# A change to a kernel

A Trainium2 kernel in raw Bass. Each change is traced through the code before it is run; then its result is given, and at the end why.

## The inputs

From the reference program:

~~~python
kernel_name = 'mk_adaln_d1_jaxref_r4_683526'
_drawn_inputs = setup_inputs
def setup_inputs(seed: int=0):
    np.random.seed(seed)
    _w = jnp.asarray
    def _L0_attn_setup():
        import jax, jax.numpy as jnp
        import numpy as np
        import math
        B, T, E = (1, 512, 256)
        H = 16
        D = E // H
        L = 64
        key = jax.random.key(seed)
        ks = jax.random.split(key, 7)
        s = lambda fan: 1.0 / math.sqrt(fan)
        return {'hidden_states': jax.random.normal(ks[0], (B, T, E), dtype=jnp.float32), 'Wq': jax.random.normal(ks[1], (E, E), dtype=jnp.float32) * s(E), 'Wk_down': jax.random.normal(ks[2], (L, E), dtype=jnp.float32) * s(E), 'Wv_down': jax.random.normal(ks[3], (L, E), dtype=jnp.float32) * s(E), 'q_to_latent': jax.random.normal(ks[4], (H, D, L), dtype=jnp.float32) * s(D), 'v_up': jax.random.normal(ks[5], (H, L, D), dtype=jnp.float32) * s(L), 'Wout': jax.random.normal(ks[6], (E, E), dtype=jnp.float32) * s(E)}
    _L0_attn_in = _L0_attn_setup()
    def _L0_ffn_setup():
        import jax, jax.numpy as jnp
        import numpy as np
        import math
        E = 16
        TOP_K = 2
        D = 256
        F = 1024
        SH = 512
        key = jax.random.key(seed)
        ks = jax.random.split(key, 10)
        s = lambda k, shape, fan: jax.random.normal(k, shape, jnp.float32) / np.sqrt(fan)
        return {'x': jax.random.normal(ks[0], (32, 64, D), jnp.float32), 'gate_w': s(ks[1], (E, D), D), 'up_w': s(ks[2], (E, F, D), D), 'up_b': s(ks[3], (E, F), D), 'gw': s(ks[4], (E, F, D), D), 'gb': s(ks[5], (E, F), D), 'down_w': s(ks[6], (E, D, F), F), 'down_b': s(ks[7], (E, D), F), 'sh_gate_w': s(ks[8], (SH, D), D), 'sh_up_w': s(ks[9], (SH, D), D), 'sh_down_w': s(jax.random.fold_in(key, 11), (D, SH), SH)}
    _L0_ffn_in = _L0_ffn_setup()
    _L0_c = _w((lambda *s: np.random.randn(*s).astype(np.float32) * 0.05)(8, 256))
    _L0_wmod = _w((lambda *s: np.random.randn(*s).astype(np.float32) * 0.05)(256, 6 * 256) * 256 ** (-0.5))
    _d = {'L0_attn_hidden_states': _L0_attn_in['hidden_states'], 'L0_attn_Wq': _L0_attn_in['Wq'], 'L0_attn_Wk_down': _L0_attn_in['Wk_down'], 'L0_attn_Wv_down': _L0_attn_in['Wv_down'], 'L0_attn_q_to_latent': _L0_attn_in['q_to_latent'], 'L0_attn_v_up': _L0_attn_in['v_up'], 'L0_attn_Wout': _L0_attn_in['Wout'], 'L0_ffn_gate_w': _L0_ffn_in['gate_w'], 'L0_ffn_up_w': _L0_ffn_in['up_w'], 'L0_ffn_up_b': _L0_ffn_in['up_b'], 'L0_ffn_gw': _L0_ffn_in['gw'], 'L0_ffn_gb': _L0_ffn_in['gb'], 'L0_ffn_down_w': _L0_ffn_in['down_w'], 'L0_ffn_down_b': _L0_ffn_in['down_b'], 'L0_ffn_sh_gate_w': _L0_ffn_in['sh_gate_w'], 'L0_ffn_sh_up_w': _L0_ffn_in['sh_up_w'], 'L0_ffn_sh_down_w': _L0_ffn_in['sh_down_w'], 'L0_c': _L0_c, 'L0_wmod': _L0_wmod}
    _x0 = _d['L0_attn_hidden_states']
    _d['L0_attn_hidden_states'] = jax.random.normal(jax.random.fold_in(jax.random.key(seed), 1), (8, 512, 256), dtype=_x0.dtype)
    del _x0
    return _d
def setup_inputs(seed=0):
    import zlib
    import numpy as np
    out = dict(_drawn_inputs(seed))
    spreads = {}
    factors = {'L0_ffn_up_b': 5.241, 'L0_ffn_gb': 5.091, 'L0_ffn_down_b': 6.25}
    for name, (base, spread) in spreads.items():
        noise = np.random.default_rng([zlib.crc32(name.encode()), seed]).standard_normal(out[name].shape)
        drawn = base * np.exp(spread * noise) if base else spread * noise
        out[name] = jnp.asarray(drawn.astype(out[name].dtype))
    for name, factor in factors.items():
        out[name] = (out[name] * factor).astype(out[name].dtype)
    return out
~~~

## The kernel

This version passes the check below. Parts that the changes do not touch are left out, as marked.

~~~python
from contextlib import ExitStack
import concourse.bass as bass
from concourse import mybir
ALU = mybir.AluOpType
ACT = mybir.ActivationFunctionType
F32 = mybir.dt.float32
F32R = mybir.dt.float32r
BF16 = mybir.dt.bfloat16
I32 = mybir.dt.int32
U32 = mybir.dt.uint32
NB = 8
T = 512
D = 256
NH = 16
DH = 16
NU = 16
NE = 16
F = 1024
SH = 512
CAP = 512
EPS = 1e-5
NEG = -1e30
ROW = D + NE + D
NP = 6
T_BIT = 1
T_SPREAD = T_BIT + 3
T_ZERO = T_BIT + 6
T_SEL = T_BIT + 31
T_TIE, T_POS, T_VAL, T_HOT, T_VAL1, T_VAL2, T_END = (T_SEL + i for i in (1, 3, 4, 5, 7, 8, 10))
N_TIE, N_POS, N_VAL, N_ALL = (T_SEL + i for i in (2, 3, 4, 7))
SPAN = {0: (0, 512), 1: (512, 384), 3: (896, 128), 2: (1024, 256)}
MSPAN = {3: (0, 512), 2: (512, 384), 0: (896, 128), 1: (1024, 256)}
BANK = {"sc": 0, "q0": 0, "k0": 1, "q1": 1, "k1": 0, "h2a": 0, "v0": 1, "v1": 1, "h2b": 0, "hTa": 0, "hTb": 0, "outa": 1,
        "outb": 0, "p0": 0, "p1": 1, "s2": 1, "h0": 0, "h1": 1, "s0": 1, "o0": 0, "o1": 1, "s1": 0}
ORDER = []
for _b in range(NB):
    for _m in range(4):
        ORDER.append(("glu", _b, _m))
# ... lines 39 to 48 stand in the diff
        return nc.dram_tensor(name, shape, dt).ap()
    def at(name, addr, shape, dt=F32):
        return nc.alloc_sbuf_tensor_at(name, shape, dt, offset=addr)
    held = ExitStack()
    def sem(name):
        return held.enter_context(nc.semaphore(name))
    def kn(src):
        return src.rearrange("(k p) n -> p k n", p=128)
    LB = held.enter_context(nc.psum_tensor("LB", [128, 1536], F32))
    MB = held.enter_context(nc.psum_tensor("MB", [128, 1536], F32))
    UB = held.enter_context(nc.psum_tensor("UB", [128, 512], F32))
    XB = held.enter_context(nc.psum_tensor("XB", [128, 512], F32))
    SPARE = (XB, UB)
    modD = dram("modD", [NB, 6, D])
    rdD = dram("rdD", [NU, 8, 512])
    hD = dram("hD", [NB, 128, 2, 2, 512])
    xD = dram("xD", [NB, 128, 4, D])
    tab = dram("tab", [NB * T, ROW])
    tabv = tab.rearrange("(b k p) r -> b p k r", k=4, p=128)
    outv = out.rearrange("b (k p) d -> b p k d", p=128)
    out2 = out.rearrange("b t d -> (b t) d")
    xv = x.rearrange("b (k p) d -> b p k d", p=128)
    wmv = wmod.rearrange("(k p) n -> p k n", p=128)
    C = at("C", 16512, [128, 512])
    ident, Gm, Lm, iotaf = C[:, 0:128], C[:, 128:256], C[:, 256:384], C[:, 384:512]
    LG = at("LG", 18560, [128, 512])
    ubT = at("ubT", 20608, [128, NE, 8])
    gbT = at("gbT", 21120, [128, NE, 8])
    W = {"wo": (at("woh", 21632, [128, 2, 256], F32R), at("wol", 23680, [128, 2, 256], F32R))}
    GPh, GPl = at("GPh", 25728, [128, 2, 240], F32R), at("GPl", 27648, [128, 2, 240], F32R)
    X = at("X", 29568, [128, 4, 4, D])
    HT = [at(f"HT{i}", 45952 + 2048 * i, [128, 512]) for i in range(2)]
    DN = [at(f"DN{i}", 50048 + 2048 * i, [128, 512]) for i in range(2)]
    D8 = [at(f"D8{i}", 54144 + 128 * i, [128, 32]) for i in range(2)]
    nf = at("nf", 54400, [128, 512])
# ... lines 84 to 127 left out
    S = at("S", 21888, [128, 512])
# ... lines 129 to 149 left out
    WG = [WG0, [at(f"WG1{p}", 91136 + 8192 * i, [128, 2, F], F32R) for i, p in enumerate("hl")]]
    WU = [WU0, [at(f"WU1{p}", 107520 + 8192 * i, [128, 2, F], F32R) for i, p in enumerate("hl")]]
# ... lines 152 to 166 left out
    shG, shU = [w[:, :, 0:SH] for w in WG[1]], [w[:, :, 0:SH] for w in WU[1]]
# ... lines 168 to 187 left out
    p_gate, p_up, p_down, p_top, p_idx, p_turn = (sem(n) for n in ("p_gate", "p_up", "p_down", "p_top", "p_idx", "p_turn"))
# ... lines 189 to 195 left out
    d_own = sem("d_own")
    d_warm = sem("d_warm")
    d_hf, d_cut, d_tb, d_eo, d_top, d_oh, d_idx, d_xt, d_spread, d_raw = (sem(n) for n in (
        "d_hf", "d_cut", "d_tb", "d_eo", "d_top", "d_oh", "d_idx", "d_xt", "d_spread", "d_raw"))
# ... lines 200 to 209 left out
    def n_glu(b, m):
        return 4 * b + m + 1
# ... lines 212 to 235 left out
    def xt_of(b):
        return XTb if b == 1 else XT[b % 2]
# ... lines 238 to 249 left out
    def sync_program(e):
# ... lines 251 to 380 left out
        def load_h(b):
            if b >= 2:
                e.wait_ge(p_up, n_glu(b - 2, 3))
# ... lines 384 to 407 left out
        for w, (kind, b, i) in enumerate(ORDER):
# ... lines 409 to 416 left out
            if w == W_TOPK:
                store_split(NB - 1)
            if kind == "glu" and i == 0 and 3 <= b < NB - 1:
# ... lines 420 to 436 left out
            if w == W_LOAD:
                e.wait_ge(p_up, n_glu(1, 3))
# ... lines 439 to 445 left out
        for x_ in range(NE - 1):
# ... lines 447 to 453 left out
    def tensor_program(e):
# ... lines 455 to 496 left out
        def h2T(b, c, name):
            e.wait_ge(g_h2, 2 * b + 2)
            ps = spare(name)
            for k in range(4):
                m = e.transpose(ps[:, k * 128:(k + 1) * 128], H2[:, k, c * 128:(c + 1) * 128], ident)
            m.then_inc(p_h2T, 1)
            free[BANK[name]] = (d_h2, 2 * b + c + 1)
        def scores(b, name):
            o = 112 - 16 * b
            e.wait_ge(d_h2, 2 * b + 2)
            ps = spare(name)
            terms3(ps[:], lambda k: GPh[:, k, o:o + 128], lambda k: GPl[:, k, o:o + 128],
                   lambda k: h2[:, 0, k, :], lambda k: h2[:, 1, k, :]).then_inc(p_sc, 1)
            free[BANK[name]] = (d_lg, b + 1)
# ... lines 511 to 546 left out
        def raw(r):
            m, w = r // 2, (shU if r % 2 else shG)
            cs = slice(128 * m, 128 * m + 128)
            if r == 0:
                e.wait_ge(c_xt[0], 16)
                e.wait_ge(d_mx, 3 * 8 * NU)
            if r < 2:
                e.wait_ge(d_cut, 2 * r + 2)
            else:
                e.wait_ge(d_raw, r - 1)
            ps = MB[:, 512 * (r % 2):512 * (r % 2) + 512]
            terms3(ps, lambda k: w[0][:, k, cs], lambda k: w[1][:, k, cs], lambda k: XT[0][:, 0, k, :],
                   lambda k: XT[0][:, 1, k, :]).then_inc(p_up if r % 2 else p_gate, 1)
# ... lines 560 to 623 left out
            if k in (0, 1):
                vproj(0, k, f"p{k}")
            if k in (2, 3):
                hT(1, k - 2, f"p{k - 2}")
            if k == 4:
                put_max(0, 0)
        for u in range(NU):
            b, odd = u // 2, u % 2
            new, new2, old, old2 = b + 1 < NB, b + 2 < NB, 1 <= b, 2 <= b
            for k in range(8):
                scored = main(u, k)
                next(scored)
                if u + 1 < NU:
                    maxima(u + 1, k, scored)
                for _ in scored:
                    pass
                if k == 0:
                    put_max(u, 1)
                if k == 4 and u + 1 < NU:
                    put_max(u + 1, 0)
                if k in (4, 5):
                    pv(u, 0, k - 4)
                if k in (0, 1) and u:
                    pv(u - 1, 1, k)
                if (u, k) == (1, 0):
                    e.wait_ge(g_w, 2)
                if not odd:
                    if k in (1, 2) and new:
                        qk(b + 1, 0, k - 1, ("q0", "k0")[k - 1])
                    if k == 3 and b >= 3:
                        scores(b - 3, "sc")
                    if k in (6, 7) and new:
                        qk(b + 1, 1, k - 6, ("q1", "k1")[k - 6])
                else:
                    if k == 1 and old2:
# ... lines 659 to 665 stand in the diff
                    if k in (5, 6) and new2:
                        hT(b + 2, k - 5, ("hTa", "hTb" if old else "p1")[k - 5])
                if u == NU - 2 and k in (1, 2, 5, 6, 7):
                    fill(4, "wo")
                if u == NU - 1:
                    if k == 3:
                        outproj(NB - 2, 0, "o0")
                        outproj(NB - 2, 1, "o1")
                    if k == 7:
# ... lines 675 to 680 stand in the diff
        h2T(NB - 2, 1, "h1")
        ticks = [0]
        def topk_step(t):
            if t == 0:
                e.wait_ge(d_top, 1)
                for k in range(4):
                    m = e.transpose(UB[:, k * 128:(k + 1) * 128], S[:, k * 128:(k + 1) * 128], ident)
                m.then_inc(p_top, 1)
            elif T_BIT <= t < T_SEL - 1:
                e.wait_ge(d_top, t + 1)
                e.matmul(XB[:, 0:1], Gm, cnt, start=True, stop=True).then_inc(p_top, 1)
            elif t == T_SEL:
                e.wait_ge(d_top, t + 1)
                e.matmul(XB[:, 1:2], Gm, cc, start=True, stop=True)
                e.matmul(XB[:, 2:3], Lm, PT[:, 511:512], start=True, stop=True).then_inc(p_top, 1)
            elif t == T_TIE + 1:
                e.wait_ge(d_top, N_TIE)
                e.matmul(XB[:, 3:4], Lm, PT[:, 511:512], start=True, stop=True).then_inc(p_top, 1)
            elif t == T_POS:
                e.wait_ge(d_top, N_POS)
                for k in range(4):
                    m = e.transpose(UB[:, k * 128:(k + 1) * 128], EQ[:, k * 128:(k + 1) * 128], ident)
                m.then_inc(p_top, 1)
        def tick():
            ticks[0] += 1
            if ticks[0] > 0 and ticks[0] % 3 == 0:
# ... lines 707 to 717 stand in the diff
            cs = slice(128 * m, 128 * m + 128)
            if n >= 6:
                e.wait_ge(a_sil, n - 1)
            terms3(ps[:, 0:512], lambda k: wg[0][:, k, cs], lambda k: wg[1][:, k, cs], lambda k: xt[:, 0, k, :],
                   lambda k: xt[:, 1, k, :], hook).then_inc(p_gate, 1)
            hook()
            if n >= 6:
                e.wait_ge(d_hf, n - 1)
            terms3(ps[:, 512:1024], lambda k: wu[0][:, k, cs], lambda k: wu[1][:, k, cs], lambda k: xt[:, 0, k, :],
                   lambda k: xt[:, 1, k, :], hook).then_inc(p_up, 1)
            hook()
        def down(n, q, slots, g0, fs):
            ps = (LB, MB)[q % 2][:, 1024:1280]
            ts = slice(128 * q, 128 * q + 128)
            if fs[0] == 0 and n >= 2:
                e.wait_ge(d_tb, n - 1)
            for f in fs:
                e.wait_ge(g_ht, g0 + f + 1)
                for t_, (a, r) in enumerate(((HTh, WD[0]), (HTh, WD[1]), (HTl, WD[0]))):
                    m = e.matmul(ps, a[:, slots[f], ts], r[:, f, :], start=(f == 0 and t_ == 0),
                                 stop=(f == len(slots) - 1 and t_ == 2), skip_group_check=True)
            if fs[-1] == len(slots) - 1:
                m.then_inc(p_down, 1)
        def index(x_):
            e.wait_ge(d_oh, 4 * x_ + 4)
            if x_:
                e.wait_ge(d_xt, 2 * x_)
            e.wait_ge(d_top, N_ALL if x_ else N_VAL)
            for k in range(32):
                m = e.matmul(UB[:, 0:8], OH[:, k, :], V4[:].rearrange("p q v j -> p (q v) j")[:, :, k * 16 + x_],
                             start=(k == 0), stop=(k == 31))
            m.then_inc(p_idx, 1)
        def turn(x_, ck):
            if ck == 0:
                e.wait_ge(c_xg[x_ % 2], 64 * (x_ // 2 + 1))
                if x_:
                    e.wait_ge(d_xt, 2 * x_ - 1)
            else:
                e.wait_ge(d_idx, x_ + 1)
                if x_:
                    e.wait_ge(d_xt, 2 * x_)
            for q in range(4):
                m = e.transpose(SPARE[ck][:, q * 128:(q + 1) * 128], XG[x_ % 2][:, q, ck * 128:(ck + 1) * 128], ident)
            m.then_inc(p_turn, 1)
        e.wait_ge(a_p, 2 * 8 * NU)
        e.wait_ge(d_raw, 8)
        ticks[0] = -1000
        for w, (kind, b, i) in enumerate(ORDER):
            if w == 6:
                o = 112 - 16 * (NB - 2)
# ... lines 768 to 779 stand in the diff
            if w in (46, 47):
                turn(0, w - 46)
# ... lines 782 to 788 stand in the diff
                    e.wait_ge(a_sc6, 1)
                for q in (2 * i, 2 * i + 1):
                    slots = [4 * (b % 2) + j for j in range(4)]
                    down(n_down(b, q) - 1, q, slots, 4 * b, (0, 1))
                    tick()
                    down(n_down(b, q) - 1, q, slots, 4 * b, (2, 3))
                    tick()
        def edown(x_, q, fs):
            n, ps, ts = n_edown(x_, q) - 1, edown_bank(q), slice(128 * q, 128 * q + 128)
            if fs[0] == 0 and q < 2:
                e.wait_ge(d_tb, n - 1)
            for f in fs:
                if q == 0 and f % 2 == 0:
                    e.wait_ge(d_cut, n_low(piece_d(x_), f // 2))
                e.wait_ge(g_ht, n_eglu(x_, f))
                e.matmul(ps, HTh[:, f, ts], WDhl[:, :, f, :], start=(f == 0), stop=False, skip_group_check=True)
                m = e.matmul(ps[:, 0:D], HTl[:, f, ts], WD[0][:, f, :], start=False, stop=(f == 7), skip_group_check=True)
            if fs[-1] == 7:
                m.then_inc(p_down, 1)
        for x_ in range(NE):
            nxt = x_ + 1 < NE
            e.wait_ge(d_xt, 2 * x_ + 2)
            for m_ in range(8):
                if m_ % 4 == 0:
                    if x_:
                        e.wait_ge(d_cut, n_low(piece_u(x_), 1 + m_ // 2))
                    else:
                        e.wait_ge(d_cut, n_low(piece_g(0)))
                        e.wait_ge(g_cut, 2 + m_ // 2)
                if x_ and m_ < 2:
                    e.wait_ge(d_tb, n_edown(x_ - 1, 2 + m_))
                glu(n_eglu(x_, m_) - 1, m_, WG[x_ % 2], WU[x_ % 2], XT[x_ % 2], no_tick)
                if nxt and m_ == (1 if x_ else 2):
                    index(x_ + 1)
                if nxt and m_ >= 6:
# ... lines 824 to 830 left out
    def scalar_program(e):
# ... lines 832 to 904 left out
        def h2T(b, c, name):
            e.wait_ge(p_h2T, 2 * b + c + 1)
            if b:
                e.wait_ge(p_sc, b)
                e.wait_ge(c_h2d, 16 * b)
            e.activation(h2[:, 0, c, :], SPARE[BANK[name]][:], ACT.Copy).then_inc(a_h2, 1)
        def cut(p, j):
            (wh, _), rv, ks, cs = cut_of(p, j)
            e.wait_ge(c_wr[p % 2], n_piece(p))
            if p == 0:
                e.wait_ge(p_v, 2 * NB)
                e.wait_ge(c_stack[0], 96 * (NU // 2))
                e.wait_ge(c_stack[1], 96 * (NU // 2))
            elif p in (piece_g(0), piece_u(0)):
                e.wait_ge(p_sc, NB)
                e.wait_ge(c_xd, 16 * NB)
            elif p > 1 and p % 3 == 1:
                e.wait_ge(p_down, n_edown((p - 4) // 3, 0) - 1)
            elif p > 1:
                e.wait_ge(p_up, n_eglu((p - 2) // 3 - 2, 7))
            e.activation(wh[:, ks, cs], rv[:, ks, cs], ACT.Copy).then_inc(a_cut, 1)
        late = []
        def flush(count=8):
            for _ in range(min(count, len(late))):
                n, slot, hfree = late.pop(0)
                e.wait_ge(d_hf, n + 1)
                if hfree:
                    e.wait_ge(p_down, hfree)
                if n == 4:
                    e.wait_ge(c_us[0], 32 * NU)
                    e.wait_ge(c_us[1], 32 * NU)
                e.activation(HTh[:, slot, :], hf_of(n)[:], ACT.Copy).then_inc(a_ht, 1)
        def glu(n, m, bias, slot, hfree):
            i = m % 2
            if n < 4:
                e.wait_ge(d_raw, 2 * n + 1)
                e.activation(RW[2 * n][:], RW[2 * n][:], ACT.Silu, bias=bias).then_inc(a_sil, 1)
            else:
                e.wait_ge(p_gate, n + 1)
# ... lines 944 to 950 stand in the diff
            e.wait_ge(p_turn, 2 * x_ + ck + 1)
            e.wait_ge(p_up, n_eglu(x_ - 2, 7) if x_ else n_glu(NB - 2, 3))
            e.activation(XT[x_ % 2][:, 0, ck, :], SPARE[ck][:], ACT.Copy).then_inc(a_xt, 1)
        def stack_k():
            e.wait_ge(d_st, 2)
            e.wait_ge(g_ks, 1)
            for r, part in enumerate((0, 0, 1)):
                e.dma_start(KS[r:48:3, 0:4, :].bitcast(F32), ST[1][0:64, part, :].bitcast(F32)).then_inc(c_stack[0], 16)
        def cast(done, dst, src):
            e.activation(dst, src, ACT.Copy).then_inc(done, 1)
        e.wait_ge(c_ct, 32)
        e.activation(sT, cT, ACT.Exp, scale=-1.0).then_inc(a_s, 1)
        e.wait_ge(c_x[0], 16)
        scale1(0, 0)
        scale1(0, 1)
        hT(0, 0, "p0")
        hT(0, 1, "p1")
        qk(0, 0, 0, "p0")
        qk(0, 0, 1, "p1")
        qk(0, 1, 0, "p0")
        stack_k()
        qk(0, 1, 1, "p1")
        e.wait_ge(p_rows, 3)
        e.activation(modS[:], LB[0:NB, :], ACT.Copy).then_inc(a_rows, 1)
        e.wait_ge(c_x[1], 16)
        scale1(1, 0)
        scale1(1, 1)
        vproj(0, 0, "p0")
        vproj(0, 1, "p1")
        hT(1, 0, "p0")
        hT(1, 1, "p1")
        put_max(0, 0)
        store_max(0, 0, 0)
        store_max(0, 0, 1)
        for u in range(NU):
            b, odd = u // 2, u % 2
            new, new2, old, old2 = b + 1 < NB, b + 2 < NB, 1 <= b, 2 <= b
            for k in range(8):
# ... lines 989 to 1003 left out
                if not odd:
                    if k in (1, 2) and new:
                        qk(b + 1, 0, k - 1, ("q0", "k0")[k - 1])
                    if k in (6, 7) and new:
# ... lines 1008 to 1010 left out
                    if k in (3, 4) and old2:
                        scale2(b - 2, k - 3)
                else:
                    if k == 1 and old2:
                        h2T(b - 2, 0, "h2a")
                    if k in (2, 3) and new:
                        vproj(b + 1, k - 2, f"v{k - 2}")
                    if k == (3 if new else 2) and old2:
                        h2T(b - 2, 1, "h2b")
                    if k == (3 if new else 0) and old:
                        split_heads(u - 2)
                    if k == 6 and not new:
# ... lines 1023 to 1032 left out
                    cast(a_w, GPh[:, :, 112:128], gr.rearrange("p (k n) -> p k n", k=2))
                if u == NU - 2 and k >= 5:
                    cut(0, k - 5)
                if (u, k) == (NU - 1, 0):
                    cut(0, 3)
        def shared_glu(b, i):
            glu(n_glu(b, i) - 1, i, 0.0, 4 * (b % 2) + i, n_down(b - 2, 3) if b >= 2 else 0)
        def cut_down(j):
            e.wait_ge(c_sd, 16)
            ks = slice(2 * j, 2 * j + 2)
            e.activation(WD[0][:, ks, :], SDR[:, ks, :], ACT.Copy).then_inc(a_sd, 1)
        def split_last(i):
            ts = slice(256 * i, 256 * i + 256)
            e.wait_ge(g_nf, NU + i)
            e.wait_ge(p_out, 2 * (NB - 1))
            e.activation(HNh[:, 1, ts], nf[:, ts], ACT.Copy).then_inc(a_hn, 1)
        cut_down(0)
        cut_down(1)
        shared_glu(0, 0)
        split_heads(NU - 2)
        shared_glu(0, 1)
        store_heads(NU - 1, 1)
        h2T(NB - 2, 0, "h0")
        h2T(NB - 2, 1, "h1")
        shared_glu(0, 2)
        shared_glu(0, 3)
        flush(1)
        shared_glu(1, 0)
        flush(2)
        shared_glu(1, 1)
        split_last(0)
        e.wait_ge(p_sc, NB - 1)
        e.wait_ge(g_nf, NU - 1)
        e.activation(SC6[:], LB[:, 1024:1536], ACT.Copy).then_inc(a_sc6, 1)
# ... lines 1067 to 1076 stand in the diff
        for w, (kind, b, i) in enumerate(ORDER):
            if w < W_TOPK:
                continue
            if w in (46, 47):
                turn(0, w - 46)
            if kind == "glu":
                shared_glu(b, i)
            elif (b, i) == (NB - 2, 1):
                flush()
            if w in W_CUTS:
                j = W_CUTS.index(w)
                cut(piece_g(0) + j // 4, j % 4)
        for x_ in range(NE):
            nxt = x_ + 1 < NE
            for m_ in range(8):
                glu(n_eglu(x_, m_) - 1, m_, gbT[:, x_, m_:m_ + 1], m_, n_edown(x_, 0) - 1)
                if m_ < 4:
                    cut(piece_d(x_), m_)
                if nxt and m_ >= 4:
                    cut(piece_g(x_ + 1), m_ - 4)
                if nxt and m_ >= 6:
                    turn(x_ + 1, m_ - 6)
            flush()
            if nxt:
                for j in range(4):
                    cut(piece_u(x_ + 1), j)
    def vector_program(e):
        own = [0]
        def kept(m):
            m.then_inc(d_own, 1)
            own[0] += 1
        def settled():
            e.wait_ge(d_own, own[0])
        def stats(b, ks, stt):
            for k in ks:
# ... lines 1112 to 1173 left out
        def h2T(b, c, name):
            e.wait_ge(a_h2, 2 * b + c + 1)
            e.tensor_tensor(h2[:, 1, c, :], SPARE[BANK[name]][:], h2[:, 0, c, :].bitcast(F32), ALU.subtract).then_inc(d_h2, 1)
        def scores(b, name):
            e.wait_ge(p_sc, b + 1)
            if b:
                e.wait_ge(d_lg, b)
            else:
                e.wait_ge(g_fill, 1)
            e.tensor_tensor(LG[:], LG[:], SPARE[BANK[name]][:], ALU.add).then_inc(d_lg, 1)
# ... lines 1184 to 1187 left out
        def last_inverses(g, i):
            rows_, ts = slice(64 * g, 64 * g + 64), slice(256 * i, 256 * i + 256)
            e.wait_ge(c_us[g], 32 * NU)
            kept(e.reciprocal(DN[1][rows_, ts], DN[1][rows_, ts]))
# ... lines 1192 to 1229 left out
        def raw(r):
            e.wait_ge(p_up if r % 2 else p_gate, r // 2 + 1)
            e.tensor_copy(RW[r][:], MB[:, 512 * (r % 2):512 * (r % 2) + 512]).then_inc(d_raw, 1)
# ... lines 1233 to 1266 left out
        for u in range(NU):
            b, odd = u // 2, u % 2
            new, new2, old, old2 = b + 1 < NB, b + 2 < NB, 1 <= b, 2 <= b
            for k in range(8):
                if u + 1 < NU:
                    maxima(u + 1, k)
                if not odd:
                    if k == 0 and old2:
                        outproj(b - 2, 1, "outb")
                    if k == 1 and old2:
                        stats2(b - 2, 0)
                        stats2(b - 2, 1)
                    if k == 1 and new:
                        qk(b + 1, 0, 0, "q0")
                    if k == 2 and old2:
                        moments2(b - 2)
                    if k == 2 and new:
                        qk(b + 1, 0, 1, "k0")
                    if k == 4 and b >= 3:
                        scores(b - 3, "sc")
                    if k == 7 and new:
                        qk(b + 1, 1, 0, "q1")
                else:
                    if k == 0 and new:
# ... lines 1291 to 1295 left out
                    if k == 2 and old2:
                        h2T(b - 2, 0, "h2a")
                    if k == (4 if new else 3) and old2:
                        h2T(b - 2, 1, "h2b")
                    if k in (6, 7) and new2:
                        hT(b + 2, k - 6)
                    if k == 7 and old and new:
                        outproj(b - 1, 0, "outa")
                if k == (3 if u == NU - 2 else 4) and u:
                    inverses(u - 1)
                gates = modS[:].rearrange("p (a r d) -> p a r d", a=2, r=3)[:, :, 2, :]
                if (u, k) == (0, 1):
                    e.wait_ge(a_rows, 1)
                    kept(e.tensor_scalar(modB[:], gates, 0.0, 0.5, ALU.is_ge, ALU.subtract))
                if (u, k) == (0, 2):
                    settled()
                    kept(e.scalar_tensor_tensor(out=modA[:], in0=modB[:], scalar=4.0, in1=gates, op0=ALU.mult, op1=ALU.mult))
                if (u, k) == (0, 3):
                    settled()
                    e.scalar_tensor_tensor(out=gates, in0=modA[:], scalar=0.5, in1=modB[:], op0=ALU.max, op1=ALU.mult)
                    e.tensor_scalar(modS[:, 4 * D:5 * D], modS[:, 4 * D:5 * D], 1.0, None, ALU.add).then_inc(d_mod, 1)
                if u == NU - 2 and k >= 5:
                    cut(e, 0, k - 5)
                if u == NU - 1:
                    if k == 0:
                        cut(e, 0, 3)
                    if k == 4:
                        for j in range(2):
                            outproj(NB - 2, j, f"o{j}")
                            add_x(NB - 2, j)
                    if k == 5:
                        stats2(NB - 2, 0)
                        stats2(NB - 2, 1)
                        moments2(NB - 2)
                    for r in {2: (0,), 3: (1,), 5: (2,)}.get(k, ()):
# ... lines 1331 to 1341 stand in the diff
                        scores(NB - 3, "sc")
                        raw(7)
        ticks = [-1000]
        def topk_step(t):
            if t == 0:
                e.wait_ge(a_score, 1)
                kept(e.tensor_scalar(S[:], S[:], 1.0, None, ALU.add))
                settled()
                e.reciprocal(S[:], S[:])
                e.memset(cur, 1 << 29).then_inc(d_top, 1)
            elif t < T_SEL:
                n = 29 - (t - T_BIT)
                if n < 29:
                    e.wait_ge(p_top, t - T_BIT + 1)
                    kept(e.tensor_scalar(drop, XB[:, 0:1], float(CAP), float(1 << (n + 1)), ALU.is_lt, ALU.mult))
                    settled()
                    if n >= 0:
                        kept(e.scalar_tensor_tensor(out=cur, in0=drop, scalar=1 << n, in1=cur, op0=ALU.bitwise_or,
                                                    op1=ALU.bitwise_xor))
                    else:
                        e.tensor_tensor(cur, cur, drop, ALU.bitwise_xor).then_inc(d_top, 1)
                if n >= 0:
                    settled()
                    if n == 29:
                        e.wait_ge(d_top, 1)
                    e.tensor_scalar(jk[:], S[:], cur.bitcast(F32), None, ALU.is_ge, ALU.add, accum_out=cnt).then_inc(d_top, 1)
                if t == T_SPREAD:
                    e.wait_ge(p_top, 1)
                    e.tensor_copy(PT[:], UB[:]).then_inc(d_spread, 1)
                if t == T_ZERO:
                    e.tensor_copy(iotab[:], iotaf)
                    kept(e.memset(SC[:], 0.0))
            elif t == T_SEL:
                e.wait_ge(d_top, T_SEL)
                e.tensor_scalar(GT[:], S[:], thr, None, ALU.is_gt, ALU.add, accum_out=cc)
# ... lines 1377 to 1379 left out
                e.tensor_tensor_scan(PT[:], EQ[:], SC[:], 0.0, ALU.add, ALU.add).then_inc(d_top, 1)
            elif t == T_TIE:
# ... lines 1382 to 1391 left out
                e.tensor_tensor_scan(PT[:], GT[:], SC[:], 0.0, ALU.add, ALU.add).then_inc(d_top, 1)
            elif t == T_POS:
# ... lines 1394 to 1396 left out
                e.scalar_tensor_tensor(out=EQ[:], in0=PT[:], scalar=offs, in1=GT[:], op0=ALU.add, op1=ALU.mult).then_inc(d_top, 1)
# ... lines 1398 to 1404 left out
                rows(slice(0, 1), d_own)
                own[0] += 1
                values(slice(0, 1))
            elif t in (T_HOT, T_HOT + 1):
                if t == T_HOT:
                    e.wait_ge(d_top, N_VAL)
                onehot(0, 2 * (t - T_HOT))
                onehot(0, 2 * (t - T_HOT) + 1)
            elif t == T_VAL1:
                index(0)
                rows(slice(1, NE), d_top)
            elif t in (T_VAL2, T_VAL2 + 1):
                values(slice(1, NE), range(2 * (t - T_VAL2), 2 * (t - T_VAL2) + 2))
        def of(tile, es):
            return tile.rearrange("p (k e) -> p k e", e=NE)[:, :, es]
        def rows(es, done):
            p_, g_ = of(PT[:], es), of(GT[:], es)
            kept(e.tensor_scalar(g_, p_, 128.0, None, ALU.is_ge))
            for v_ in (256.0, 384.0):
                settled()
                kept(e.scalar_tensor_tensor(out=g_, in0=p_, scalar=v_, in1=g_, op0=ALU.is_ge, op1=ALU.add))
            settled()
            e.scalar_tensor_tensor(out=of(R[:], es), in0=g_, scalar=-128.0, in1=p_, op0=ALU.mult, op1=ALU.add).then_inc(done, 1)
        def values(es, qs=range(4)):
            for q in qs:
                e.tensor_scalar(of(V4[:, q, 0, :], es), of(GT[:], es), float(q), VR[:, 0:1], ALU.is_equal, ALU.mult)
                m = e.scalar_tensor_tensor(out=of(V4[:, q, 1, :], es), in0=of(GT[:], es), scalar=float(q), in1=of(VB[:], es),
                                           op0=ALU.is_equal, op1=ALU.mult)
            m.then_inc(d_top, 1)
        def tick():
            ticks[0] += 1
            if ticks[0] > 3 and ticks[0] % 3 == 0:
                topk_step(ticks[0] // 3)
        def onehot(x_, part):
            ks = slice(8 * part, 8 * part + 8)
            rv = R[:].rearrange("p (k e) -> p k e", e=NE)[:, ks, x_:x_ + 1].broadcast_to([128, 8, 128])
            if x_:
                e.wait_ge(p_idx, x_)
            e.tensor_tensor(OH[:, ks, :], rv, iotab[:].unsqueeze(1).broadcast_to([128, 8, 128]), ALU.is_equal).then_inc(d_oh, 1)
        def index(x_):
            e.wait_ge(p_idx, x_ + 1)
            if x_ >= 3:
                e.wait_ge(c_xg[(x_ - 3) % 2], 64 * ((x_ - 3) // 2 + 1))
                e.wait_ge(c_scat, 64 * (x_ - 2))
            kept(e.tensor_copy(sm2[:], UB[:, 0:8]))
            settled()
            sv = sm2[:].rearrange("p (q v) -> p q v", v=2)
            e.scalar_tensor_tensor(out=IDX[x_ % 3][:], in0=sv[:, :, 1], scalar=128.0, in1=sv[:, :, 0], op0=ALU.mult,
                                   op1=ALU.add).then_inc(d_idx, 1)
        def turn(x_, ck):
            e.wait_ge(a_xt, 2 * x_ + ck + 1)
            e.tensor_tensor(XT[x_ % 2][:, 1, ck, :], SPARE[ck][:], XT[x_ % 2][:, 0, ck, :].bitcast(F32), ALU.subtract).then_inc(d_xt, 1)
        def glu(n, m, bias):
            i = m % 2
            if n < 4:
                e.wait_ge(d_raw, 2 * n + 2)
            else:
                e.wait_ge(p_up, n + 1)
            e.wait_ge(a_sil, n + 1)
            if n >= 6:
                e.wait_ge(g_ht, n - 1)
            up = RW[2 * n + 1][:] if n < 4 else (LB, MB)[i][:, 512:1024]
            e.scalar_tensor_tensor(out=hf_of(n)[:], in0=up, scalar=bias, in1=sil_of(n)[:], op0=ALU.add,
                                   op1=ALU.mult).then_inc(d_hf, 1)
        def shared_glu(b, i):
            glu(n_glu(b, i) - 1, i, 0.0)
        def shared_down(b, q):
            n = n_down(b, q)
            e.wait_ge(p_down, n)
            last = b == NB - 1
            if last:
                e.wait_ge(c_l7, 32)
            else:
                e.wait_ge(c_gbt, 16 * (b + 1))
            if n > 2:
                e.wait_ge(g_eo, n - 2)
            e.tensor_tensor(tb[q % 2][:], (LB, MB)[q % 2][:, 1024:1280], (GB7 if last else GBt)[:], ALU.mult).then_inc(d_tb, 1)
        for i in range(3):
            shared_glu(0, i)
        h2T(NB - 2, 0, "h0")
        h2T(NB - 2, 1, "h1")
        shared_glu(0, 3)
        shared_glu(1, 0)
        last_inverses(1, 0)
        normalise(0)
        last_inverses(1, 1)
# ... lines 1491 to 1515 stand in the diff
        for w, (kind, b, i) in enumerate(ORDER):
            if w < W_TOPK:
                continue
# ... lines 1519 to 1529 stand in the diff
                    tick()
                    tick()
                    shared_down(b, q)
            if w in W_CUTS:
                j = W_CUTS.index(w)
                if j < 4:
                    cut(e, piece_g(0), j)
            if w in (43, 45, 47):
                onehot(1, (w - 43) // 2)
        for x_ in range(NE):
            nxt = x_ + 1 < NE
            for m_ in range(8):
                glu(n_eglu(x_, m_) - 1, m_, ubT[:, x_, m_:m_ + 1])
                if x_ == 0 and m_ == 0:
                    onehot(1, 3)
                if m_ < 4:
                    cut(e, piece_d(x_), m_)
                if nxt and m_ == (1 if x_ else 2):
                    index(x_ + 1)
                if nxt and m_ >= 4:
                    cut(e, piece_g(x_ + 1), m_ - 4)
                if x_ + 2 < NE and (2 if x_ else 3) <= m_ < (5 if x_ else 6):
                    onehot(x_ + 2, m_ - (2 if x_ else 3))
                if nxt and m_ >= 6:
                    turn(x_ + 1, m_ - 6)
            if nxt:
                cut(e, piece_u(x_ + 1), 0)
                cut(e, piece_u(x_ + 1), 1)
            if x_ + 2 < NE:
                onehot(x_ + 2, 3)
            for q in range(4):
                n, ps = n_edown(x_, q), edown_bank(q)
                e.wait_ge(p_down, n)
                e.wait_ge(c_db[x_ % 2], 16 * (x_ // 2 + 1))
# ... lines 1564 to 1582 left out
    def pool_program(e):
# ... lines 1584 to 1666 left out
        for u in range(NU):
            b, odd = u // 2, u % 2
            new2, old, old2 = b + 2 < NB, 1 <= b, 2 <= b
            for k in range(8):
# ... lines 1671 to 1681 left out
                if not odd:
                    if k == 0 and old2:
# ... lines 1684 to 1686 left out
                    if k == 2 and old2:
                        moments(b - 2, d_mv2, mv2, rs2, nm2, g_rs2)
                    if k in (4, 7) and old2:
# ... lines 1690 to 1711 left out
        def glu(n, m, slot, hfree):
            e.wait_ge(a_ht, n + 1)
            if hfree:
                e.wait_ge(p_down, hfree)
            e.tensor_tensor(HTl[:, slot, :], hf_of(n)[:], HTh[:, slot, :].bitcast(F32), ALU.subtract).then_inc(g_ht, 1)
# ... lines 1717 to 1726 left out
        def cut(j):
            (wh, wl), rv, ks, cs = cut_of(piece_u(0), j)
            e.wait_ge(d_top, N_ALL)
            e.wait_ge(a_cut, n_cut(piece_u(0), j))
            e.tensor_tensor(wl[:, ks, cs], rv[:, ks, cs], wh[:, ks, cs].bitcast(F32), ALU.subtract).then_inc(g_cut, 1)
        def index(x_, qs=range(4)):
# ... lines 1733 to 1739 left out
        for w, (kind, b, i) in enumerate(ORDER):
# ... lines 1741 to 1743 left out
            if w == W_INDEX:
# ... lines 1745 to 1748 left out
            if w == W_INDEX + 1:
                index(0, (2, 3))
            n = n_glu(b, i) - 1
            if kind == "glu" and n:
                pb, pm = (n - 1) // 4, (n - 1) % 4
                glu(n - 1, pm, 4 * (pb % 2) + pm, n_down(pb - 2, 3) if pb >= 2 else 0)
            elif (kind, b, i) == ("down", NB - 2, 1):
                glu(4 * NB - 1, 3, 4 * ((NB - 1) % 2) + 3, n_down(NB - 3, 3))
# ... lines 1757 to 1764 left out
        for x_ in range(NE):
            for m_ in range(8):
                if m_:
                    glu(n_eglu(x_, m_ - 1) - 1, m_ - 1, m_ - 1, n_edown(x_, 0) - 1)
                if m_ == (1 if x_ else 2) and x_ + 1 < NE:
                    index(x_ + 1)
            glu(n_eglu(x_, 7) - 1, 7, 7, n_edown(x_, 0) - 1)
# ... lines 1772 to 1839 left out
~~~

## The check

Each version is built for the chip and then run in the instruction-level simulator with its race detector on. The run must end, and the outputs must be finite and agree with the reference within bounds. A version can fail by a data race, a semaphore race, a deadlock, NaN or inf, wrong values, a read of memory that it has not written, or a refusal by the build. The simulator fills memory that was never written with NaN and refuses most reads of bytes that still belong to an earlier tile. The race detector takes semaphore waits and drains, with what follows from them, as order. Queue order serves between TensorE's matmuls and transposes, except in the row-tile case below; on another engine it does not order a compute instruction's write after an earlier compute instruction's read, whatever the distance. It also counts as data races, when nothing orders them, two engines on one PSUM bank and 32-partition quadrant, reads included; two matmuls from different row tiles of one tiling mode into one bank and quadrant; and two Pool instructions in which different Q7 cores both read or both write the same 16 partitions, the cores being counted from each operand's start partition. A wait on an engine's compute instruction covers its earlier compute instructions. Most reads of SBUF or PSUM bytes last written under another tensor's name are refused, padding included.

## Change 1, to the kernel above

~~~diff
--- before.py
+++ after.py
@@ -39,10 +39,11 @@
         if _b and _m > 1:
             ORDER.append(("down", _b - 1, _m - 2))
 ORDER += [("down", NB - 1, 0), ("down", NB - 1, 1)]
-W_TOPK = 10
+ORDER[9], ORDER[10] = ORDER[10], ORDER[9]
+W_TOPK = 11
 W_LOAD = 13
 W_CUTS = (18, 20, 22, 24, 42, 43, 44, 45)
-W_INDEX = 41
+W_INDEX = 42
 def block_program(nc, x, wq, wkd, wvd, q2l, vup, wo, gate, uw, ub, gw, gb, dw, db, sg, su, sd, ct, wmod,
                   cst, cpos, out):
     def dram(name, shape, dt=F32):
@@ -659,7 +660,7 @@
                         h2T(b - 2, 0, "h2a")
                     if k in (2, 3) and new:
                         vproj(b + 1, k - 2, f"v{k - 2}")
-                    if k == (3 if new else 2) and old2:
+                    if k == 3 and old2 and new:
                         h2T(b - 2, 1, "h2b")
                     if k in (6, 7) and old and new:
                         outproj(b - 1, k - 6, ("outa", "outb")[k - 6])
@@ -675,6 +676,8 @@
                         scores(NB - 3, "sc")
                     for r in {1: (0,), 2: (1,), 4: (2,), 5: (3, 4), 6: (5, 6), 7: (7,)}.get(k, ()):
                         raw(r)
+                    if k == 2:
+                        h2T(NB - 3, 1, "h2b")
         pv(NU - 1, 1, 0)
         pv(NU - 1, 1, 1)
         h2T(NB - 2, 0, "h0")
@@ -707,11 +710,6 @@
                 topk_step(ticks[0] // 3 - 1)
         def no_tick():
             pass
-        parts = [0]
-        def last_scores():
-            parts[0] += 1
-            if parts[0] == 2:
-                scores(NB - 1, "s0")
         def glu(n, m, wg, wu, xt, hook):
             i = m % 2
             ps = (LB, MB)[i]
@@ -768,12 +766,14 @@
                 e.wait_ge(d_h2, 2 * (NB - 2) + 2)
                 terms3(LB[:, 1024:1536], lambda k: GPh[:, k, o:o + 128], lambda k: GPl[:, k, o:o + 128],
                        lambda k: h2[:, 0, k, :], lambda k: h2[:, 1, k, :]).then_inc(p_sc, 1)
+            if w == 7:
                 outproj(NB - 1, 0, "o1")
                 outproj(NB - 1, 1, "o0")
-            if w == 8:
+            if w == 10:
                 h2T(NB - 1, 0, "h0")
                 h2T(NB - 1, 1, "h1")
             if w == W_TOPK:
+                scores(NB - 1, "s0")
                 ticks[0] = -2
             if w == W_INDEX:
                 index(0)
@@ -782,7 +782,7 @@
             if kind == "glu" and b:
                 if i == 0:
                     e.wait_ge(c_xt[b % 2], 16 * (b // 2 + 1))
-                glu(n_glu(b, i) - 1, i, shG, shU, xt_of(b), last_scores if w == 8 else tick)
+                glu(n_glu(b, i) - 1, i, shG, shU, xt_of(b), tick)
             elif kind == "down":
                 if b == 0 and i == 0:
                     e.wait_ge(g_sd, 2)
@@ -944,7 +944,7 @@
                 if n >= 6:
                     e.wait_ge(d_hf, n - 1)
                 e.activation(SIL[i][:], (LB, MB)[i][:, 0:512], ACT.Silu, bias=bias).then_inc(a_sil, 1)
-                if n >= 8:
+                if n >= 9:
                     flush()
             late.append((n, slot, hfree))
         def turn(x_, ck):
@@ -1067,10 +1067,12 @@
         split_last(1)
         flush(2)
         shared_glu(1, 2)
+        flush(1)
+        shared_glu(1, 3)
+        shared_glu(2, 0)
         h2T(NB - 1, 0, "h0")
         h2T(NB - 1, 1, "h1")
-        flush(2)
-        shared_glu(1, 3)
+        flush(1)
         e.wait_ge(d_lg, NB)
         e.wait_ge(c_xd, 16 * NB)
         e.activation(S[:], LG[:], ACT.Exp, scale=-1.0).then_inc(a_score, 1)
@@ -1331,11 +1333,11 @@
                         raw(r)
                     if k == 6:
                         raw(3)
+                        raw(4)
                         last_inverses(0, 0)
-                        raw(4)
-                        last_inverses(0, 1)
                     if k == 7:
                         raw(5)
+                        last_inverses(0, 1)
                         shift2(NB - 2, 0)
                         raw(6)
                         shift2(NB - 2, 1)
@@ -1491,25 +1493,26 @@
         split_heads(0)
         normalise(1)
         split_heads(1)
+        shared_glu(1, 1)
         for j in range(2):
             outproj(NB - 1, j, f"o{1 - j}")
             add_x(NB - 1, j)
         stats2(NB - 1, 0)
         stats2(NB - 1, 1)
+        shared_glu(1, 2)
         last_h2()
-        shared_glu(1, 1)
-        shared_glu(1, 2)
+        shared_down(0, 0)
+        shared_down(0, 1)
         h2T(NB - 1, 0, "h0")
         h2T(NB - 1, 1, "h1")
         e.wait_ge(a_sc6, 1)
         e.wait_ge(d_lg, NB - 2)
         e.tensor_tensor(LG[:], LG[:], SC6[:], ALU.add).then_inc(d_lg, 1)
-        shared_down(0, 0)
+        shared_glu(1, 3)
+        shared_glu(2, 0)
         scores(NB - 1, "s0")
-        shared_down(0, 1)
         topk_step(0)
         topk_step(T_BIT)
-        shared_glu(1, 3)
         shared_down(0, 2)
         shared_down(0, 3)
         ticks[0] = -2
@@ -1519,11 +1522,11 @@
             if w in (46, 47):
                 turn(0, w - 46)
             if kind == "glu":
-                if w >= W_INDEX - 1:
+                if w >= W_INDEX - 2:
                     shared_glu(b, i)
                 for _ in range(4):
                     tick()
-                if w < W_INDEX - 1:
+                if w < W_INDEX - 2:
                     shared_glu(b, i)
             else:
                 for q in (2 * i, 2 * i + 1):
~~~

### Trace

1. Hunks.
- H1: swaps `ORDER[9]` and `ORDER[10]`; `W_TOPK` 10→11; `W_INDEX` 41→42.
- H2, H3: tensor `h2T(NB-3,1,"h2b")` moves behind `raw(1)` at u=15, k=2 (XB, MB).
- H4 to H6: `last_scores` is removed; `outproj(7)` goes to w=7, `h2T(7)` to w=10, `scores(7,"s0")` to w=11.
- H7: scalar in-glu `flush()` starts at n≥9.
- H8: scalar prelude reordered, `shared_glu(2,0)` added.
- H9: vector `raw(4)` and `last_inverses` reordered.
- H10: vector prelude reordered, `shared_glu(2,0)` added.
- H11: threshold becomes `W_INDEX - 2`.

2. New ORDER. w0-3 glu(0,·), w4 glu(1,0), w5 glu(1,1), w6 glu(1,2), w7 down(0,0), w8 glu(1,3), w9 glu(2,0), w10 down(0,1), w11 glu(2,1), w12 glu(2,2), w13 down(1,0). Batch b≥3 starts at 4+6(b-1): w40 glu(7,0), w41 glu(7,1), w42 glu(7,2), w43 down(6,0), w46/47 down(7,·). H11: 42-2 = 40 = 41-1, the same threshold. Scalar and vector skip w<11, and their preludes now cover n=0..8 and down(0,0..3), each once.

3. H2/H3. At u=15 `new` is false, so the old call stood at k=2 before `raw(1)`; now it follows it. Only two TensorE groups swap, and `p_h2T` still counts in order. `raw(1)` waits `d_cut` 4, issued by vector at k=0. The "h2b" call needs XB freed by `d_h2` 11, vector k=2, which precedes vector `raw(0)` and waits only on "h2a". No cycle. H9 swaps copies MB→RW with reciprocals on DN[1]; `d_raw` still counts 1..8 in order.

4. Scalar flush counts. `late` after glu 0..3 is [0,1,2,3]. flush(1) pops 0; glu4; flush(2) pops 1,2; glu5; flush(2) pops 3,4; glu6; flush(1) pops 5; glu7; glu8 (no flush inside); h2T(7,·); flush(1) pops 6. Glu9 flushes 7 and 8. Each pop waits `d_hf >= n+1`.

5. Deadlock walk, w6 to w9.
- Tensor w6: SC6 scores wait `d_h2` 14 (early vector prelude); gate6 waits `a_sil` 5, up6 waits `d_hf` 5 (vector glu4). Vector glu5 needs `p_up` 6 and `a_sil` 6, giving `d_hf` 6.
- w7: `outproj(7)` needs the split heads, which precede glu5 on vector and glu6 on scalar. down(0,0..1) waits `g_ht` 1..4 and `a_sc6`; scalar gives `a_ht` 4 after `d_hf` 4.
- Vector glu6 waits `g_ht` 5. Pool issues glu(4) at w5, needing `a_ht` 5, from the second flush(2). `d_hf` reaches 7.
- w8: gate7 waits `a_sil` 6, up7 `d_hf` 6. w9: gate8 waits `a_sil` 7, up8 `d_hf` 7. Scalar glu7 waits `p_gate` 8 and `d_hf` 6; glu8 waits `p_gate` 9 and `d_hf` 7. All are met before vector reaches h2T(7).

6. Deadlock walk, w9 to w13.
- w9 also waits `c_xt[0]` 32. `load_h(2)` waits `p_up` ≥ 4; its place in the sync queue is left out, as is the place of `last_h2`'s pool partner.
- w10: `h2T(7)` waits `g_h2` 16, after vector `last_h2`. down q=2 waits `d_tb` 1 and q=3 `d_tb` 2, both issued by vector before its h2T(7).
- Vector glu7 waits `g_ht` 6 (`a_ht` 6, pool w6). Vector glu8 waits `g_ht` 7: the last flush(1) needs `d_hf` 7, and pool issues glu(6) at w8. Pool at w9 blocks on `a_ht` 8 until scalar glu9.
- w11: scores(7) waits `d_h2` 16; gate9 waits `a_sil` 8. With `ticks[0] = -2`, the first `topk_step(0)` is the fifth tick and waits `d_top` 1: vector scores(7), scalar Exp (`d_lg` 8, `c_xd` 128), vector step 0. The `c_xd` store of batch 7 is left out.
- Vector `shared_down(0,2)` waits `g_eo` 1; pool's position for that increment is left out. Scalar glu9 needs `p_gate` 10 and `d_hf` 8, neither behind that wait, so pool passes w9. Pool at w11 needs `a_ht` 9, flushed in the same glu9.
No cycle shows in the printed lines.

7. SIL and hf buffers. SIL[0] at n=8 overwrites n=6 after `d_hf` 7. hf_of(8) waits `g_ht` 7, which covers scalar's read of hf(6) through `a_ht` 7. HTh slot 0 for n=8 waits `p_down >= n_down(0,3)`, given at w10. These counts line up.

8. LB[:,1024:1536]. SC6 scores are written at w6 and copied by scalar; down(0,0) overwrites after `a_sc6` 1, still printed. Vector reads it after `p_down` 1. Closed by that wait.

9. UB: can tensor `topk_step(0)` overwrite the batch-7 scores early? BANK "s0" = 1 = UB. Vector's `LG += UB` precedes its `topk_step(0)`, whose last instruction raises `d_top` 1, and a wait covers that engine's earlier instructions. Tensor's `e.wait_ge(d_top, 1)` closes it. XB at step T_BIT waits `d_top` 2, later than vector's h2T(7,0) read.

10. Spare banks at w7, w10, w11. `spare(name)` is left out; `free[...]` is set by each user, and the user order on tensor is outproj, h2T, scores as before. The SC6 scores at w6 read h2 of batch 6; scalar h2T(7) overwrites after `p_sc` 7 and `c_h2d` 112.

11. LG. Vector adds SC6 after `d_lg` 6, then scores(7) waits `d_lg` 7; scalar reads after `d_lg` 8. The chain holds.

12. S at 21888..23936 overlaps woh/wol (21632..25728), which outproj(7) reads at w7. The Exp waits `d_lg` 8, after vector's outproj consumers. Ordered.

13. Tick budget. T_SEL=32, T_END=42, T_VAL1=39. Vector runs w11..47: old start had 38 steps, new has 37, at 4 ticks each (2+2 for down), so 148 ticks. Step t falls at tick 3t from -2, i.e. call 3t+2. `index(0)` (t=39) is call 119: w = 11+29 = 40 under that count, while tensor `index(0)` is at w=42. That disagrees, so test it on the old code: call 119 fell at w=39 with tensor index at 41, the same offset of 2, though a vector wait on `p_idx` there would precede glu(7,0). For w≥40 the glu comes first. New: at w40 vector does glu28, then waits `p_idx` 1; tensor w41 glu29 needs `d_hf` 28 and `a_sil` 28, both available; index(0) at w42 needs `d_oh` 4 and `d_top` N_VAL, given earlier. Tensor T_POS (t=35, count 108) needs 110 calls from w11; at 4 per step that is w38, matching the shifted offset. Scalar glu29 needs `d_hf` 28. No cycle. Step 41 (call 125) lands at w42, before `onehot(1,0)` at w43, which waits `p_idx` 1.

14. After W_INDEX. Pool `index(0)` runs at w42 and w43; `turn(0)` at w46 waits `c_xg[0]` 64. UB: `index(0)` follows `d_top` N_VAL=36; `turn(0,1)` waits `d_idx` 1. The swap turns w9 into a glu with i=0, b=2; the sync branch requires b≥3, so it is not taken.

15. Weighing. No certain fault appears in the printed lines. Residual risk, in order: a race on a spare bank or XT[0] hidden in omitted helpers, then a deadlock through omitted sync or pool positions. The riskiest new access is scores(7) in UB directly followed by the top-k transposes, closed by `e.wait_ge(d_top, 1)`. The forecast is a pass.

Verdict before the run: it passes the check (chance of passing: 66 in 100).

### Result

The version failed with a data race.

~~~text
RaceCondition: Single-core race (core 0)
READ(R_149) without proper synchronization with prior op WRITE(R_149) which is DVE instruction #1497, but this READ is only synchronized with DVE instructions through #1496.
Prior Instruction I-8148 : DVE TensorScalarPtr wait:S[d_own]>=115 out=[dt.bfloat16@R_149_set+1:[[512, 128], [16, 32], [1, 15]]] in=[dt.float32@GT_131_set+1:[[512, 128], [16, 32], [1, 15]], -128, dt.float32@PT_132_set+1:[[512, 128], [16, 32], [1, 15]]] op0=AluOpType.mult reverse0=False op1=AluOpType.add reverse1=False apply_transpose=False is_tensor_scalar_addr=False is_scalar_tensor_tensor=True is_tensor_tensor_scan=False negate_second_output=False  update:S[d_top]++1
Current Instruction I-8174 : DVE TensorTensor wait:S[p_idx]>=1 out=[dt.bfloat16@OH_147_set:[[4096, 128], [1, 1024]]] in=[dt.bfloat16@R_149_set+1:[[512, 128], [16, 8], [0, 128]], dt.bfloat16@iotab_126_set:[[128, 128], [0, 8], [1, 128]]] op=AluOpType.is_equal  update:S[d_oh]++1
~~~

## Trying a fix

The prior operation, waiting `d_own` >= 115, is the last write of `rows(slice(1, NE), d_top)`, #1497; the current one is `onehot(1, 0)` at w=43, waiting only `p_idx` >= 1. Order reaches #1496, through `settled()`.
Tensor's `index(0)` waits `d_top` `N_VAL` = 36; these rows raise it to 37. Formerly they ran in call 119 at w=39, before glu28; at w=42 the wait for `p_up` 31 covered them through tensor's `d_hf` 29. `W_TOPK` = 11 puts call 119 at w=40, where `W_INDEX - 2` issues glu28 first, so `d_hf` 29 precedes the rows.
The repair must order R's write before its reader. A wait in `onehot` serves every later expert and placement. `N_ALL` = 39 leaves no uncounted increment.

~~~diff
--- before.py
+++ after.py
@@ -1443,4 +1443,5 @@
             if x_:
                 e.wait_ge(p_idx, x_)
+                e.wait_ge(d_top, N_ALL)
             e.tensor_tensor(OH[:, ks, :], rv, iotab[:].unsqueeze(1).broadcast_to([128, 8, 128]), ALU.is_equal).then_inc(d_oh, 1)
         def index(x_):
~~~

The rows give `d_top` 37 and the two `values` steps 38 and 39, in calls 122 and 125, at w=41 and w=42. All precede `onehot(1, 0)` on the vector queue, so the wait can be met and covers the write of R. It adds no cross-engine dependency and uses no space. The remaining risk is a second fault of the reordering, later in the run or in left-out lines; a pass is likely. Chance of passing: 84 in 100.

The patched version passed the check.

The pass confirms that the added wait closes the race and deadlocks nothing; the patched version was not run on a chip. The patch cures the fault: `d_top` 39 includes the rows' own increment, 37. It also orders `onehot(1, 0)` behind both `values` steps. Another place would be glu28 after the ticks at w=40, with `W_INDEX - 1` in both tests; no run tried that.

## Why change 1 failed

The rule comes from the check, which takes semaphore waits and drains as order: a VectorE read after a VectorE write needs one, and queue position does not count. Before the change no wait named R; the read borrowed its order from a glu round trip through TensorE.

The message reports a missing order, not a stale value: the Trainium skill, "VectorE: DVE Perf Modes", says one intervening DVE op removed the stale reads measured there, and several intervene here. Likely only the checker objects; chip not run.

The trace in hindsight. Step 13 had the numbers and closed too early. It placed call 119 at w=40, noted "For w≥40 the glu comes first", and ended: "Step 41 (call 125) lands at w42, before `onehot(1,0)` at w43, which waits `p_idx` 1." It took issue order plus that wait as sufficient, and tested the shifted ticks for deadlock only. No step asked who writes R.

The printed code shows the gap. At T_VAL1, `index(0)` waits `p_idx` 1 and `rows(slice(1, NE), d_top)` follows it, so `p_idx` 1 cannot cover the write. `onehot(0, …)` is guarded by `e.wait_ge(d_top, N_VAL)`, while `onehot(1, …)` had no such wait until the patched version. The producers of `g_eo` and `c_gbt` are left out, and the message shows that they give no later order.

"The same offset of 2" holds for `W_INDEX` only; the distance to the fixed w=43 fell from four steps to three. Step 15 therefore named the wrong riskiest access, and its forecast of a pass was wrong: the write of R, the read and the missing wait are all printed, and only the left-out producers of `g_eo` and `c_gbt` kept the fault from being certain before the run.

To carry over. When a schedule constant shifts one chain of steps while other calls stay at literal positions, list each buffer that the shifted chain and a call at a fixed position share, where either of them writes it. For each, trace the wait chain again, same-engine pairs included, because an order borrowed from an unrelated semaphore round trip can drop out.
